# A change to a kernel

A Trainium2 kernel in raw Bass. Each change is traced through the code before it is run; then its result is given, and at the end why.

## The inputs

From the reference program:

~~~python
kernel_name = 'mk_adaln_ffn_d1_seqx_r8_534d3f'
~~~

The reference program's inputs, by name, type and shape:

~~~text
x: float32 [128, 32, 512]
cond_512: float32 [128, 64]
L0_cond_weights: float32 [4, 32, 32, 3]
L0_cond_biases: float32 [4, 32]
L0_cond_mod_w: float32 [4, 32, 64]
L0_cond_mod_b: float32 [4, 32]
L0_ffn_gate_w: float32 [16, 512]
L0_ffn_bias: float32 [16]
L0_ffn_Wg: float32 [16, 256, 512]
L0_ffn_Wu: float32 [16, 256, 512]
L0_ffn_Wd: float32 [16, 512, 256]
L0_ffn_Sg: float32 [256, 512]
L0_ffn_Su: float32 [256, 512]
L0_ffn_Sd: float32 [512, 256]
~~~

## The kernel

This version passes the check below. Parts that the changes do not touch are left out, as marked.

~~~python
from contextlib import ExitStack
import concourse.bass as bass
from concourse import mybir
P = 128
F32 = mybir.dt.float32
F32R = mybir.dt.float32r
BF16 = mybir.dt.bfloat16
I32 = mybir.dt.int32
U32 = mybir.dt.uint32
ALU = mybir.AluOpType
ACT = mybir.ActivationFunctionType
AX_X = mybir.AxisListType.X
def mk_adaln_ffn(nc, x, styleT, cw, cb, modT, mod_b, gateT, ebias, Wup, Wdn, Sup, Sdn, out):
    B, C, L = x.shape
    NL, _, _, K = cw.shape
    SD = styleT.shape[0]
    E, _, HC, I2 = Wup.shape
    I, H = I2 // 2, HC * P
    TOPK = 4
    T = B * C
    G = T // P
    NB = P // C
# ... lines 23 to 26 left out
    COLS = T // P
    PAD = 2 * P
    TAPS = (3, 6, 3, 6)
    TAP0 = (0, 3, 9, 12)
    NT = sum(TAPS)
    UP, SAME, DOWN, SQ = K, K + 1, K + 3, K + 6
    NM = K + 6
    Q = P // C
    W = 2 * L // Q
    SCALE = 1.0 / float(C * K * K) ** 0.5
    assert L == 512 and H == L and C * NB == P and 2 * I == 512 and NL == 4 and K == 3
# ... lines 38 to 43 stand in the diff
    with ExitStack() as ctx:
        def sb(name, shape, dt=F32):
            return ctx.enter_context(nc.sbuf_tensor(name, shape, dt))
        def sem(name):
            return ctx.enter_context(nc.semaphore(name))
        bank = [ctx.enter_context(nc.psum_tensor(f"bank{i}", [P, 512], F32)) for i in range(8)]
        ident = sb("ident", [P, P])
        tri = sb("tri", [P, P], BF16)
        ones = sb("ones", [P, P], BF16)
        iota_e = sb("iota_e", [P, E])
# ... lines 54 to 61 stand in the diff
        wsq = sb("wsq", [P, NL, C, K])
        big = sb("big", [P, NM + 4, Q, C])
        cwt = [sb("cwt_hi", [P, NM, P], F32R), sb("cwt_lo", [P, NM, P], F32R)]
        wsqt = sb("wsqt", [P, NL, P])
        modwt = sb("modwt", [SD, NL, NB, C])
        styt = sb("styt", [SD, B])
        modb = sb("modb", [P, NL])
        cbias = sb("cbias", [P, NL])
        s = sb("s", [P, NL, B])
        s2 = sb("s2", [P, NL, B])
        dv = sb("dv", [P, NL, B])
# ... lines 73 to 79 stand in the diff
        gnat = sb("gnat", [P, HC, E])
        gwt = sb("gwt", [P, HC, 2, E], F32R)
        all_lists = sb("all_lists", [P, E * COLS, 2])
        zrow = sb("zrow", [P, H])
# ... lines 84 to 95 left out
        t2 = sb("t2", [P, NB, W])
        t3 = sb("t3", [P, NB, W])
        t3f = sb("t3f", [P, NB])
        hrow = sb("hrow", [P, 2, NB, L // Q])
        orow = sb("orow", [P, 2, L])
        xt = [sb("xt_hi", [P, 2, HC, P], F32R), sb("xt_lo", [P, 2, HC, P], F32R)]
# ... lines 102 to 128 stand in the diff
        before = sb("before", [P, E + 1, E])
        iota_b = sb("iota_b", [P, E + 1], I32)
# ... lines 131 to 148 left out
        names = ("style_loaded taps_loaded bias_loaded gate_loaded iota_done consts_done dve_step taps_ready mats_ready wsqt_ready "
                 "s_psum diag_t wts_hi wts_lo dem_psum sqrt_done s_ready scales_ready "
                 "raw_loaded w_hi w_lo fill_written "
                 "x_loaded0 x_loaded1 base_loaded0 base_loaded1 x0_hi x0_lo "
# ... lines 153 to 159 stand in the diff
        S = {n: sem(n) for n in names}
        LANDS = {nc.gpsimd.engine: "pool", nc.scalar.engine: "act", nc.vector.engine: "dve", nc.tensor.engine: "pe"}
        def land(eng):
            eng.sem_inc(S[f"landed_{LANDS[eng.engine]}"], 1)
# ... lines 164 to 169 left out
        def lo_passes(pe, dst, terms, last=True):
# ... lines 171 to 177 left out
        def routed(eng, first_job, other_jobs):
# ... lines 179 to 181 left out
            with eng.Fori(0, turns) as p:
                first = eng.value_load(table[0:1, bass.ds(p * 2, 1), 2], min_val=0, max_val=JOBS)
                for u in range(2):
                    i = p * 2 + u
                    def one():
                        at = first_job(i, first, 1 - u)
# ... lines 188 to 198 left out
        def matrices(eng, blocks, copy):
            for q in blocks:
                rows = slice(C * q, C * q + C)
# ... lines 202 to 205 left out
                for at, many, l, back in ((SAME, 2, 2, q + 1), (DOWN, 3, 3, 2 * q)):
                    for m in range(many):
                        lo, hi = max(0, back - Q * m), min(Q, back - Q * m + TAPS[l])
                        if lo < hi:
                            tap = TAP0[l] + Q * m - back
                            r = copy(big[rows, at + m, lo:hi, :], mats[rows, tap + lo:tap + hi])
# ... lines 212 to 217 stand in the diff
            sp.dma_start(modwt[:], modT).then_inc(S["style_loaded"], 16)
            sp.dma_start(styt[:], styleT).then_inc(S["style_loaded"], 16)
            for q in range(Q):
                sp.dma_start(wnat[C * q:C * q + C].rearrange("o l i k -> o l (i k)"),
# ... lines 222 to 225 left out
            sp.dma_start(wdraw[:], Sdn).then_inc(S["raw_loaded"], 16)
            sp.dma_start(xraw[:, 1, :], x_rows[P:2 * P, :]).then_inc(S["x_loaded1"], 16)
# ... lines 228 to 235 stand in the diff
                if not (isinstance(g, int) and g == 0):
                    sp.wait_ge(S["l1_done"], g * 2)
                for q, (plane, src, dst) in enumerate(((1, 0, 1), (0, 0, 0), (1, 0, 0), (0, 1, 0))):
                    n = W - src - dst
                    for b in range(NB):
                        sp.dma_start(x1[C * q:C * q + C, :, b, dst:dst + n].bitcast(F32),
                                     x1p[C * b:C * b + C, :, plane, src:src + n].bitcast(F32)).then_inc(S["x1_stacked"], 16)
# ... lines 243 to 246 left out
            def body(g, par, k, head=False, tail=0):
                if tail < 2:
                    if tail < 1 or g < G - 1:
                        stack(g + 1)
                    if tail < 1 and not (isinstance(g, int) and g == G - 3):
                        sp.wait_ge(S["x0_hi"], g + 2)
                        sp.wait_ge(S["x0_lo"], g + 2)
                        sp.dma_start(xraw[:, 1 - par, :], x_rows[bass.ds(P * (g + 3), P), :]).then_inc(S[f"x_loaded{1 - par}"], 16)
                if not head:
                    sp.wait_ge(S["o_ready"], g)
                    sp.dma_start(out[bass.ds(P * (g - 1), P), :], orow[:, 1 - par, :]).then_inc(S[f"o_written{1 - par}"], 16)
                    if tail < 1:
                        sp.dma_start(xbase[:, 1 - par, :], x_rows[bass.ds(P * (g + 1), P), :]).then_inc(S[f"base_loaded{1 - par}"], 16)
                if tail < 2:
                    sp.wait_ge(S["h_ready"], g + 1)
                    for q in range(Q):
                        sp.dma_start(h_rows[bass.ds(P * g, P), q * (L // Q):(q + 1) * (L // Q)].rearrange("(b c) w -> c b w", b=NB),
                                     hrow[C * q:C * q + C, par]).then_inc(S[f"h_written{par}"], 16)
            def load_expert(number):
                sp.dma_start(wraw[:], Wup[bass.ds(number, 1)].rearrange("a p c i -> p (a c) i")).then_inc(S["raw_loaded"], 16)
                sp.dma_start(wdraw[:], Wdn[bass.ds(number, 1)].rearrange("a p c h -> p (a c) h")).then_inc(S["raw_loaded"], 16)
# ... lines 268 to 272 left out
            with sp.Fori(1, (G - 4) // 2) as it:
                for u in range(2):
                    body(it * 2 + (1 + u), (1 + u) % 2, None)
            body(G - 3, 1, None)
            body(G - 2, 0, None, tail=1)
# ... lines 278 to 285 stand in the diff
            with sp.Fori(0, experts) as i:
                sp.wait_ge(S["w_lo"], (i + 2) * (HC + IC))
                load_expert(sp.value_load(table[0:1, bass.ds(i + 1, 1), 0], min_val=0, max_val=E - 1))
            sp.wait_ge(S["raw_loaded"], (experts + 2) * 32)
            sp.sem_inc(S["landed_sp"], 1)
        @block.gpsimd
# ... lines 292 to 298 stand in the diff
            pool.memset(ones[:], 1.0).then_inc(S["iota_done"], 1)
            pool.wait_ge(S["iota_done"], 7)
            pool.affine_select(out=ident[:], in_=ident[:], compare_op=ALU.not_equal, fill=1.0, base=0,
# ... lines 302 to 321 stand in the diff
            pool.wait_ge(S["h_written1"], 16 * Q * (G // 2))
            def column(i):
                return pool.value_load(table[0:1, bass.ds(i, 1), 1], min_val=0, max_val=(E - 1) * COLS)
            def gather(u):
                pool.indirect_dma_start(out=xg[:, u, :], out_offset=None, in_=h_rows,
                                        in_offset=bass.IndirectOffsetOnAxis(ap=gid[:, u, :], axis=0)).then_inc(S[f"b_gathered{u}"], 16)
# ... lines 328 to 332 left out
            pool.wait_ge(S["o_written0"], 16 * (G // 2))
            pool.wait_ge(S["o_written1"], 16 * (G // 2))
            def add(u):
                pool.indirect_dma_start(out=out, out_offset=bass.IndirectOffsetOnAxis(ap=sid[:, u, :], axis=0),
                                        in_=yb[:, u, :], in_offset=None, compute_op=ALU.add).then_inc(S[f"b_added{u}"], 16)
# ... lines 338 to 349 left out
            def job(j, here, ahead):
                for u in range(2):
                    pool.wait_ge(S[f"b_gathered{u}"], 16 * (j + 1))
                    land(pool)
                    pool.tensor_copy(gid[:, u, :], all_ids[:, bass.ds(ahead + u, 1)]).then_inc(S["gather_id"], 1)
# ... lines 355 to 360 left out
                for u in range(2):
                    pool.tensor_copy(sid_next[:, u, :], all_ids[:, bass.ds(here + u, 1)]).then_inc(S["scatter_id"], 1)
# ... lines 363 to 365 left out
            with pool.Fori(0, experts) as i:
                here, ahead = column(i), column(i + 1)
                first = pool.value_load(table[0:1, bass.ds(i, 1), 2], min_val=0, max_val=JOBS)
                last = pool.value_load(table[0:1, bass.ds(i, 1), 4], min_val=0, max_val=JOBS - 1)
                with pool.If(first < last):
                    with pool.Fori(first, last) as j:
                        at = in_lists((j - first) * 2 + here, 0, E * COLS - 4)
# ... lines 373 to 381 left out
        def _(act):
# ... lines 383 to 388 left out
            for q in range(Q):
                act.dma_start(modb[C * q:C * q + C, :], mod_b.rearrange("l c -> c l"), allow_slow_non_contiguous=True).then_inc(S["bias_loaded"], 16)
                act.dma_start(cbias[C * q:C * q + C, :], cb.rearrange("l c -> c l"), allow_slow_non_contiguous=True).then_inc(S["bias_loaded"], 16)
            act.dma_start(biasrow[:], ebias.rearrange("(a e) -> a e", a=1).broadcast_to([P, E])).then_inc(S["bias_loaded"], 16)
            act.wait_ge(S["taps_ready"], 1)
            matrices(act, range(Q // 2, Q), lambda dst, src: act.activation(dst, src, ACT.Copy)).then_inc(S["mats_ready"], 1)
            for n, (src, at, m) in enumerate(MATRICES):
                act.wait_ge(S["diag_t"], n + 1) if src is not None else act.wait_ge(S["mats_ready"], 2)
                act.activation(cwt[0][:, at:at + m, :].rearrange("p t m -> p (t m)"), of_matrices(src, at, m),
                               ACT.Copy).then_inc(S["wts_hi"], 1)
            def first_in(g, par, k):
                act.wait_ge(S[f"x_loaded{par}"], 16 * (k + 1))
                land(act)
                act.activation(x0[0][:, 1:L + 1], xraw[:, par, :], ACT.Copy, scale=own[:, 0, bass.ds(g, 1)]).then_inc(S["x0_hi"], 1)
            def evac(g, samples, src, dst, l, done):
                for n, b in enumerate(samples):
                    r = act.activation(dst[:, n], src[:, n], ACT.Identity, scale=cA[:, l, bass.ds(g * NB + b, 1)],
                                       bias=cB[:, l, bass.ds(g * NB + b, 1)])
                r.then_inc(done, 1)
            def layer0(g):
                act.wait_ge(S["l0_done"], g + 1)
                if not (isinstance(g, int) and g == 0):
                    act.wait_ge(S["x1_ready"], g * 2)
# ... lines 412 to 418 stand in the diff
                    act.wait_ge(S["xt_t"], g)
                    act.activation(xt[0][:, 0].rearrange("p q (b c) -> p q b c", b=NB),
                                   bank[5][:].rearrange("p (b q c) -> p q b c", b=NB, q=Q), ACT.Copy).then_inc(S["xt_hi"], 1)
                if tail < 1:
                    layer0(g + 1)
                if tail < 2:
                    for ph in range(2):
                        act.wait_ge(S["l1_done"], g * 2 + (ph + 1))
                        if stage:
                            act.wait_ge(S["x2_ready"], g * 4 - 2 + 2 * ph)
# ... lines 429 to 434 left out
                if stage:
# ... lines 436 to 438 left out
                    act.activation(sg[:, 0, :], bank[6][:, 0:I], ACT.Sigmoid).then_inc(S["sg_ready"], 1)
                for ph in range(2):
# ... lines 441 to 443 left out
                    if tail < 2:
                        act.wait_ge(S["l2_done"], g * 2 + (ph + 1))
                        if stage:
                            act.wait_ge(S["x3_ready"], g * 4 - 2 + 2 * ph)
# ... lines 448 to 458 stand in the diff
                        act.wait_ge(S[f"h_written{par}"], k[0] * (16 * Q))
                        act.wait_ge(S["xt_t"], g - 1)
                    land(act)
                    evac(g, range(NB), bank[1][:].rearrange("p (b w) -> p b w", b=NB), hrow[:, par], 3, S["h_ready"])
# ... lines 463 to 470 left out
            layer0(0)
            first_in(1, 1, 0)
# ... lines 473 to 485 stand in the diff
                act.wait_ge(S["b_xt_t"], j * 2 + (u + 1))
                act.activation(xt[0][:, u].rearrange("p c t -> p (c t)"), bank[4 + u][:], ACT.Copy).then_inc(S["b_xt_hi"], 1)
            for u in range(2):
                turned_in(0, u)
            def job(j, ahead, b):
# ... lines 491 to 493 left out
                def gate(u):
                    act.wait_ge(S["b_up"], j * 2 + (u + 1))
                    act.activation(sg[:, u, :], bank[u][:, 0:I], ACT.Sigmoid).then_inc(S["b_sg"], 1)
# ... lines 497 to 517 left out
        def _(dve):
            count = [0]
            def link(ins):
                ins.then_inc(S["dve_step"], 1)
                count[0] += 1
                dve.wait_ge(S["dve_step"], count[0])
            flat = lambda a: a.rearrange("p l i k -> p (l i) k")
            dve.memset(zrow[:], 0.0)
            dve.memset(epsb[:], 1e-8)
            dve.memset(big[:].rearrange("p t b c -> p (t b c)"), 0.0)
            for a in range(2):
                dve.memset(x0[a][:, 0:L + 2:L + 1].bitcast(F32), 0.0)
# ... lines 530 to 536 stand in the diff
                            pad_i[:].rearrange("p (n a) -> p n a", n=1).broadcast_to([P, E * COLS // 2, 2]))
            link(dve.tensor_copy(iota_e[:], iota_ei[:]))
            dve.tensor_copy(tok[:], tok_i[:])
            dve.tensor_scalar(region[:], iota_e[:], float(T), None, ALU.mult)
            link(dve.tensor_scalar(thresh[:], iota_e[:], float(JOB), None, ALU.mult))
# ... lines 542 to 544 left out
            dve.memset(tsum[:], 0.0).then_inc(S["consts_done"], 1)
            def owns(n, a):
                for b in range(NB):
                    rows = slice(C * b, C * b + C)
                    r = dve.tensor_copy(own[rows, n, :], a[rows, 0, :].rearrange("p (g b) -> p g b", b=NB)[:, :, b])
                return r
            dve.wait_ge(S["taps_loaded"], 16 * Q)
# ... lines 552 to 571 left out
            ins = dve.reduce_sum(mats[:, NT:NT + 4, :].rearrange("p l i -> p (l i)"), flat(wsq[:]), AX_X)
            link(ins)
            dve.memset(tsum[:], 0.0).then_inc(S["taps_ready"], 1)
            matrices(dve, range(Q // 2), dve.tensor_copy).then_inc(S["mats_ready"], 1)
            dve.wait_ge(S["s_psum"], 1)
            dve.wait_ge(S["bias_loaded"], 16 * (2 * Q + 1))
# ... lines 578 to 583 left out
            for n, (src, at, m) in enumerate(MATRICES):
                dve.wait_ge(S["wts_hi"], n + 1)
                dve.tensor_tensor(cwt[1][:, at:at + m, :].rearrange("p t m -> p (t m)"), of_matrices(src, at, m),
                                  cwt[0][:, at:at + m, :].rearrange("p t m -> p (t m)").bitcast(F32), ALU.subtract).then_inc(S["wts_lo"], 1)
            def first_in(g, par, k):
                dve.wait_ge(S["x0_hi"], g + 1)
                dve.scalar_tensor_tensor(out=x0[1][:, 1:L + 1], in0=xraw[:, par, :], scalar=own[:, 0, bass.ds(g, 1)],
                                         in1=x0[0][:, 1:L + 1].bitcast(F32), op0=ALU.mult, op1=ALU.subtract).then_inc(S["x0_lo"], 1)
# ... lines 592 to 601 left out
            link(inverse(2))
            stt(out=cA[:, 1, :], in0=s[:, 1, :], scalar=SCALE, in1=s[:, 2, :], op0=ALU.mult, op1=ALU.mult)
            stt(out=cA[:, 2, :], in0=d[:, 2, :], scalar=SCALE, in1=s[:, 3, :], op0=ALU.mult, op1=ALU.mult)
            dve.tensor_scalar(cA[:, 3, :], d[:, 3, :], SCALE, None, ALU.mult)
# ... lines 606 to 612 stand in the diff
            def weights_lo(n, b, c):
                dst = wup[b][1][:, c, :] if c < HC else wdn[b][1][:, c - HC, :]
# ... lines 615 to 618 left out
            base = [count[0], 0, None]
            def step(ins):
                base[1] += 1
                ins.then_inc(S["dve_step"], 1)
                dve.wait_ge(S["dve_step"], base[0] + base[1] if base[2] is None else base[2] + base[1])
            def minus(lo, src, hi):
                return dve.tensor_tensor(lo, src, hi.bitcast(F32), ALU.subtract)
            def layer0(g):
                dve.wait_ge(S["t1_ready"], g + 1)
                if not (isinstance(g, int) and g == 0):
                    dve.wait_ge(S["x1_stacked"], g * (16 * Q * NB))
# ... lines 630 to 649 stand in the diff
                    dve.tensor_tensor(turned(xt[1]), bank[5][:].rearrange("p (b q c) -> p q b c", b=NB, q=Q),
# ... lines 651 to 664 stand in the diff
                if stage:
                    dve.wait_ge(S["sg_ready"], g)
                    step(dve.tensor_tensor(z[:, 0, :], sg[:, 0, :], bank[6][:, 0:I], ALU.mult))
                    dve.tensor_tensor(z[:, 0, :], z[:, 0, :], bank[6][:, I:2 * I], ALU.mult).then_inc(S["z_ready"], 1)
                for ph in range(2):
# ... lines 670 to 673 left out
                    if tail < 2:
                        two = slice(2 * ph, 2 * ph + 2)
# ... lines 676 to 681 left out
                        dve.wait_ge(S["t3_ready"], g * 2 + (ph + 1))
# ... lines 683 to 688 left out
                        dve.wait_ge(S["x3_ready"], g * 4 + (2 * ph + 1))
                        if ph == 1:
                            minus(x3[1][half, 1, :, 0], t3f[half], x3[0][half, 1, :, 0])
# ... lines 692 to 717 stand in the diff
                    dve.wait_ge(S["down_done"], g)
                    dve.wait_ge(S[f"base_loaded{1 - par}"], (k + 1) * 16)
                    if not (early and g < 3):
                        dve.wait_ge(S[f"o_written{1 - par}"], k * 16)
                    dve.tensor_tensor(orow[:, 1 - par, :], xbase[:, 1 - par, :], bank[5][:], ALU.add).then_inc(S["o_ready"], 1)
            assert P * E * COLS == P << 9 and COLS * P == T and P == 1 << 7
            layer0(0)
# ... lines 725 to 742 stand in the diff
            rows = lambda a: a.rearrange("p (a e) -> p a e", a=1).broadcast_to([P, E + 1, E])
            dve.tensor_copy(cnt[:, 1:E], bank[7][:, 1:E])
            link(dve.tensor_scalar(cnt[:, 0:1], bank[7][:, 0:1], 1.0, None, ALU.max))
            link(dve.tensor_tensor(over[:], wide(cnt[:]), thresh[:].rearrange("p (a m) -> p a m", a=1).broadcast_to([P, E, E]), ALU.is_gt))
# ... lines 747 to 780 left out
            dve.memset(tsum[:], 0.0).then_inc(S["b_zt_lo"], 2)
# ... lines 782 to 784 left out
            def job(j, ahead, b, at):
# ... lines 786 to 788 left out
                def glu(u):
                    dve.wait_ge(S["b_sg"], j * 2 + (u + 1))
                    dve.tensor_tensor(z[:, u, :], sg[:, u, :], bank[u][:, 0:I], ALU.mult).then_inc(S["dve_step"], 1)
                    dve.wait_ge(S["dve_step"], j * 2 + (count[0] + u + 1))
                    dve.tensor_tensor(z[:, u, :], z[:, u, :], bank[u][:, I:2 * I], ALU.mult).then_inc(S["b_z"], 1)
# ... lines 794 to 797 left out
                def weighted(u):
                    dve.wait_ge(S["b_down"], j * 2 + (u + 1))
                    dve.wait_ge(S[f"b_added{u}"], 16 * (j + 2))
                    dve.tensor_scalar(yb[:, u, :], bank[6 + u][:], all_lists[:, bass.ds(at + u, 1), 1], None,
                                      ALU.mult).then_inc(S["b_y"], 1)
# ... lines 803 to 815 left out
            def first_job(i, first, b):
                at = dve.value_load(table[0:1, bass.ds(i, 1), 1], min_val=0, max_val=(E - 1) * COLS)
# ... lines 818 to 824 left out
        def _(pe):
# ... lines 826 to 829 left out
            pe.wait_ge(S["iota_done"], 9)
# ... lines 831 to 839 left out
            def up(u, b):
# ... lines 841 to 847 left out
            def layer0(g):
# ... lines 849 to 854 left out
                hi_passes(pe, bank[0][:], same)
                pe.wait_ge(S["x0_lo"], g + 1)
# ... lines 857 to 874 stand in the diff
                        pe.wait_ge(S["o_ready"], g - 1)
                    for c in range(HC):
                        r = pe.transpose(bank[5][:, P * c:P * c + P], hrow[:, 1 - par, c, :], ident[:])
                    r.then_inc(S["xt_t"], 1)
                if tail < 2:
# ... lines 880 to 885 left out
                    for ph in range(2):
# ... lines 887 to 889 left out
                        pe.wait_ge(S["x1_stacked"], (g + 1) * (16 * Q * NB))
                        hi_passes(pe, dst, terms)
                        lo_passes(pe, dst, terms).then_inc(S["l1_done"], 1)
                if stage:
# ... lines 894 to 900 left out
                    lo_passes(pe, bank[6][:], up(0, 0)).then_inc(S["up_done"], 1)
                if tail < 2:
                    if stage:
                        pe.wait_ge(S["t3_ready"], g * 2)
                    for ph in range(2):
# ... lines 906 to 910 left out
                        pe.wait_ge(S["x2_ready"], g * 4 + (2 * ph + 1))
                        if ph == 1:
                            hi_passes(pe, bank[1][:, 0:NB], first)
                        hi_passes(pe, dst, terms)
                        pe.wait_ge(S["x2_ready"], g * 4 + (2 * ph + 2))
                        if ph == 1:
                            lo_passes(pe, bank[1][:, 0:NB], first)
# ... lines 918 to 925 stand in the diff
                        pe.wait_ge(S["t1_ready"], g + 2)
                    elif not (early and g == 1):
                        pe.wait_ge(S["logit_ready"], g - 1)
# ... lines 929 to 939 left out
                if tail < 2:
                    pe.wait_ge(S["t2_ready"], g * 2 + 1)
                    dst = bank[1][:].rearrange("p (b w) -> p b w", b=NB)
                    terms = [columns(DOWN, P, lambda a: x3[a][:, 1, :, 0:W // 2]),
                             columns(DOWN + 1, P, lambda a: x3[a][:, 0, :, 1:W // 2 + 1]),
                             columns(DOWN + 2, P, lambda a: x3[a][:, 1, :, 1:W // 2 + 1])]
                    pe.wait_ge(S["x3_ready"], g * 4 + 3)
                    hi_passes(pe, dst, terms)
# ... lines 948 to 965 stand in the diff
                    pe.wait_ge(S["o_ready"], G)
                else:
# ... lines 968 to 974 left out
            def job(j, ahead, b):
# ... lines 976 to 981 left out
                lo_passes(pe, bank[0][:], up(0, b)).then_inc(S["b_up"], 1)
# ... lines 983 to 987 left out
                lo_passes(pe, bank[1][:], up(1, b)).then_inc(S["b_up"], 1)
# ... lines 989 to 1009 left out
def _laid_out(inputs):
# ... lines 1011 to 1013 left out
    NB = P // x.shape[1]
    E, I, H = Wg.shape
    up = lambda g, u: np.concatenate([g, u], -2).swapaxes(-1, -2).reshape(*g.shape[:-2], P, H // P, 2 * I)
# ... lines 1017 to 1032 left out
def kernel(**inputs):
# ... lines 1034 to 1043 left out
    B, C, L = inputs["x"].shape
# ... lines 1045 to 1048 left out
~~~

## The check

Each version is built for the chip and then run in the instruction-level simulator with its race detector on. The run must end, and the outputs must be finite and agree with the reference within bounds. A version can fail by a data race, a semaphore race, a deadlock, NaN or inf, wrong values, a read of memory that it has not written, or a refusal by the build. The simulator fills memory that was never written with NaN and refuses most reads of bytes that still belong to an earlier tile.

## Change 1, to the kernel above

~~~diff
--- before.py
+++ after.py
@@ -38,6 +38,10 @@
     JOBS = TOPK * T // JOB + E
     BK = (1 / 8, 3 / 8, 3 / 8, 1 / 8)
     UPK = tuple(2 * b for b in BK)
+    R = 4
+    ROUNDS = G // R - 1
+    LAST = R * ROUNDS
+    assert G % R == 0 and R % 2 == 0
     x_rows = x.rearrange("b c l -> (b c) l")
     h_rows = nc.dram_tensor("h_rows", [T + PAD, H], F32, kind="Internal").ap()
     lists = nc.dram_tensor("lists", [P * E * COLS, 2], F32, kind="Internal").ap()
@@ -54,8 +58,8 @@
         iota_ei = sb("iota_ei", [P, E], I32)
         region = sb("region", [P, E])
         thresh = sb("thresh", [P, E])
-        tok = sb("tok", [P, 1])
-        tok_i = sb("tok_i", [P, 1], I32)
+        tok = sb("tok", [P, R])
+        tok_i = sb("tok_i", [P, R], I32)
         pad_i = sb("pad_i", [P, 2], I32)
         wnat = sb("wnat", [P, NL, C, K])
         mats = sb("mats", [P, NT + 4, C])
@@ -73,7 +77,7 @@
         d = sb("d", [P, NL, B])
         cA = sb("cA", [P, NL, B])
         cB = sb("cB", [P, NL, B])
-        edge = sb("edge", [P, B])
+        edge = sb("edge", [P, B, 2])
         own = sb("own", [P, 3, G])
         epsb = sb("epsb", [P, 1])
         biasrow = sb("biasrow", [P, E])
@@ -102,27 +106,26 @@
         sg = sb("sg", [P, 2, I])
         z = sb("z", [P, 2, I])
         zt = [sb("zt_hi", [P, 2, IC, P], F32R), sb("zt_lo", [P, 2, IC, P], F32R)]
-        logit = sb("logit", [P, E])
-        lpart = sb("lpart", [P, E])
-        sig = sb("sig", [P, E])
-        sc = sb("sc", [P, E])
-        top = sb("top", [P, 8])
-        topi = sb("topi", [P, 8], U32)
-        topf = sb("topf", [P, TOPK])
-        tsum = sb("tsum", [P, 1])
-        tsum2 = sb("tsum2", [P, 1])
-        trec = sb("trec", [P, 1])
-        hot = sb("hot", [P, TOPK, E])
-        mask = sb("mask", [P, E], BF16)
-        cum = sb("cum", [P, 2, E], BF16)
-        pos = sb("pos", [P, E])
-        hotpos = sb("hotpos", [P, TOPK, E])
-        key = sb("key", [P, TOPK])
-        key_i = sb("key_i", [P, TOPK], I32)
-        lane_i = sb("lane_i", [P, TOPK], I32)
-        col_i = sb("col_i", [P, TOPK], I32)
-        place = sb("place", [P, 2, TOPK], I32)
-        entry = sb("entry", [P, 2, TOPK, 2])
+        logit = sb("logit", [P, R, E])
+        sig = sb("sig", [P, R, E])
+        sc = sb("sc", [P, R, E])
+        top = sb("top", [P, R, 8])
+        topi = sb("topi", [P, R, 8], U32)
+        topf = sb("topf", [P, R, TOPK])
+        tsum = sb("tsum", [P, R])
+        tsum2 = sb("tsum2", [P, R])
+        trec = sb("trec", [P, R])
+        hot = sb("hot", [P, R, TOPK, E])
+        mask = sb("mask", [P, R + 1, E], BF16)
+        msum = sb("msum", [P, E], BF16)
+        pos = sb("pos", [P, R, E])
+        hotpos = sb("hotpos", [P, R, TOPK, E])
+        key = sb("key", [P, R, TOPK])
+        key_i = sb("key_i", [P, R, TOPK], I32)
+        lane_i = sb("lane_i", [P, R, TOPK], I32)
+        col_i = sb("col_i", [P, R, TOPK], I32)
+        place = sb("place", [P, 3, R, TOPK], I32)
+        entry = sb("entry", [P, 3, R, TOPK, 2])
         cnt = sb("cnt", [P, E])
         over = sb("over", [P, E, E])
         njobs = sb("njobs", [P, E])
@@ -153,7 +156,7 @@
                  "l0_done l1_done l2_done l3_done t1_ready t2_ready t3_ready h_ready "
                  "x1_ready x1_stacked x2_ready x3_ready xt_t xt_hi xt_lo up_done sg_ready z_ready "
                  "logits_done sig_ready mask_ready prefix_done place_ready zt_t zt_hi zt_lo down_done "
-                 "o_ready h_written0 h_written1 o_written0 o_written1 scattered0 scattered1 "
+                 "o_ready h_written0 h_written1 o_written0 o_written1 scattered scattered0 scattered1 "
                  "lists_loaded count_done table_ready ids_ready logit_ready "
                  "gather_id b_gathered0 b_gathered1 b_xt_t b_xt_hi b_xt_lo b_up b_sg b_z b_zt_t b_zt_hi b_zt_lo "
                  "b_down b_y scatter_id b_added0 b_added1 landed_pool landed_act landed_dve landed_pe landed_sp").split()
@@ -212,6 +215,10 @@
             return r
         def of_matrices(src, at, m):
             return big[:, at:at + m].rearrange("p t q c -> p (t q c)") if src is None else bank[src][:, 0:m * P]
+        def scored(g, u):
+            if isinstance(g, int):
+                return 1 if g > LAST else R if g >= R and g % R == 0 else 0
+            return R if u == 0 else 0
         block = ctx.enter_context(nc.Block())
         @block.sync
         def _(sp):
@@ -228,8 +235,7 @@
             for g in range(2):
                 sp.dma_start(xbase[:, g, :], x_rows[P * g:P * g + P, :]).then_inc(S[f"base_loaded{g}"], 16)
             sp.wait_ge(S["consts_done"], 1)
-            for n in range(PAD // P):
-                sp.dma_start(h_rows[T + P * n:T + P * n + P, :], zrow[:]).then_inc(S["fill_written"], 16)
+            sp.dma_start(h_rows[T:T + P, :], zrow[:]).then_inc(S["fill_written"], 16)
             sp.dma_start(lists.rearrange("(p n) w -> p n w", p=P), all_lists[:]).then_inc(S["fill_written"], 16)
             def stack(g):
                 sp.wait_ge(S["x1_ready"], g * 2 + 2)
@@ -278,8 +284,9 @@
             sp.dma_start(xbase[:, 1, :], x_rows[P * (G - 1):P * G, :]).then_inc(S["base_loaded1"], 16)
             body(G - 1, 1, None, tail=1)
             body(G, 0, None, tail=2)
-            sp.wait_ge(S["scattered0"], 16 * TOPK * (G // 2))
-            sp.wait_ge(S["scattered1"], 16 * TOPK * (G // 2))
+            sp.wait_ge(S["scattered"], 16 * TOPK * R * ROUNDS + 16)
+            for par in range(2):
+                sp.wait_ge(S[f"scattered{par}"], 16 * TOPK * (R // 2))
             sp.dma_start(all_lists[:], lists.rearrange("(p n) w -> p n w", p=P)).then_inc(S["lists_loaded"], 16)
             sp.wait_ge(S["table_ready"], 1)
             experts = sp.value_load(meta[0:1, 1:2], min_val=1, max_val=E)
@@ -292,7 +299,7 @@
         def _(pool):
             pool.iota(iota_ei[:], pattern=[[1, E]], base=0, channel_multiplier=0).then_inc(S["iota_done"], 1)
             pool.iota(iota_b[:], pattern=[[1, E + 1]], base=0, channel_multiplier=0).then_inc(S["iota_done"], 1)
-            pool.iota(tok_i[:], pattern=[[0, 1]], base=0, channel_multiplier=1).then_inc(S["iota_done"], 1)
+            pool.iota(tok_i[:], pattern=[[P, R]], base=0, channel_multiplier=1).then_inc(S["iota_done"], 1)
             pool.iota(pad_i[:], pattern=[[P, 2]], base=T, channel_multiplier=1).then_inc(S["iota_done"], 1)
             pool.memset(ident[:], 0.0).then_inc(S["iota_done"], 1)
             pool.memset(tri[:], 1.0).then_inc(S["iota_done"], 1)
@@ -302,20 +309,23 @@
                                pattern=[[-1, P]], channel_multiplier=1).then_inc(S["iota_done"], 1)
             pool.affine_select(out=tri[:], in_=tri[:], compare_op=ALU.is_gt, fill=0.0, base=0,
                                pattern=[[1, P]], channel_multiplier=-1).then_inc(S["iota_done"], 1)
-            pool.wait_ge(S["fill_written"], 16 * (PAD // P + 1))
+            pool.wait_ge(S["fill_written"], 16 * 2)
+            pool.dma_start(h_rows[T + P:T + 2 * P, :], zrow[:]).then_inc(S["scattered"], 16)
             assert PAD // P == 2
             for n in range(PAD // P):
                 pool.dma_start(out[T + P * n:T + P * n + P, :], zrow[:]).then_inc(S[f"b_added{n}"], 16)
-            def scatter(g, par):
-                pool.wait_ge(S["place_ready"], g + 1)
+            def scatter(number, home, groups, done):
+                pool.wait_ge(S["place_ready"], number)
                 land(pool)
-                for k in range(TOPK):
-                    pool.indirect_dma_start(
-                        out=lists, out_offset=bass.IndirectOffsetOnAxis(ap=place[:, par, k:k + 1], axis=0),
-                        in_=entry[:, par, k, :], in_offset=None).then_inc(S[f"scattered{par}"], 16)
-            with pool.Fori(0, G // 2) as it:
-                for u in range(2):
-                    scatter(it * 2 + u, u)
+                for r in range(groups):
+                    for k in range(TOPK):
+                        pool.indirect_dma_start(
+                            out=lists, out_offset=bass.IndirectOffsetOnAxis(ap=place[:, home, r, k:k + 1], axis=0),
+                            in_=entry[:, home, r, k, :], in_offset=None).then_inc(S[done], 16)
+            with pool.Fori(0, ROUNDS) as it:
+                scatter(it + 1, 2, R, "scattered")
+            for r in range(R):
+                scatter(ROUNDS + r + 1, r % 2, 1, f"scattered{r % 2}")
             pool.wait_ge(S["table_ready"], 1)
             pool.wait_ge(S["ids_ready"], 1)
             pool.wait_ge(S["h_written0"], 16 * Q * (G // 2))
@@ -412,7 +422,7 @@
                 land(act)
                 act.activation(t1[:], bank[0][:].rearrange("p (w two) -> p two w", two=2), ACT.Identity,
                                scale=own[:, 1, bass.ds(g, 1)], bias=own[:, 2, bass.ds(g, 1)]).then_inc(S["t1_ready"], 1)
-            def body(g, par, k, tail=0):
+            def body(g, u, par, k, tail=0):
                 early = isinstance(g, int)
                 stage = not (early and g == 0)
                 if stage:
@@ -448,11 +458,10 @@
                         land(act)
                         evac(g, (2 * ph, 2 * ph + 1), bank[3 + ph][:].rearrange("p (b w) -> p b w", b=2),
                              t3[:, 2 * ph:2 * ph + 2, :], 2, S["t3_ready"])
-                if stage:
+                many = scored(g, u)
+                if many:
                     act.wait_ge(S["logit_ready"], g)
-                    if not (early and g == 1):
-                        act.wait_ge(S["mask_ready"], g - 1)
-                    act.activation(sig[:], logit[:], ACT.Sigmoid).then_inc(S["sig_ready"], 1)
+                    act.activation(sig[:, 0:many], logit[:, 0:many], ACT.Sigmoid).then_inc(S["sig_ready"], 1)
                 if tail < 2:
                     act.wait_ge(S["l3_done"], g + 1)
                     if not (early and g < 2):
@@ -473,13 +482,13 @@
             for c in range(HC + IC):
                 weights_hi(0, 0, c)
             act.wait_ge(S["scales_ready"], 2)
-            for g in range(3):
-                body(g, g % 2, (g // 2, (g + 1) // 2))
-            with act.Fori(0, (G - 6) // 2) as it:
-                body(it * 2 + 3, 1, (it + 1, it + 2))
-                body(it * 2 + 4, 0, (it + 2, it + 2))
-            for g in range(G - 3, G + 1):
-                body(g, g % 2, (g // 2, (g + 1) // 2), tail=max(0, g - G + 2))
+            for g in range(R):
+                body(g, 0, g % 2, (g // 2, (g + 1) // 2))
+            with act.Fori(0, ROUNDS - 1) as it:
+                for u in range(R):
+                    body(it * R + (R + u), u, u % 2, (it * (R // 2) + (R + u) // 2, it * (R // 2) + (R + u + 1) // 2))
+            for g in range(LAST, G + 1):
+                body(g, 0, g % 2, (g // 2, (g + 1) // 2), tail=max(0, g - G + 2))
             for c in range(HC + IC):
                 weights_hi(1, 1, c)
             def turned_in(j, u):
@@ -530,7 +539,8 @@
                 dve.memset(x1[:, a, :, 0:W:W - 1].bitcast(F32), 0.0)
                 dve.memset(x2[a][:, :, W:W + 2].bitcast(F32), 0.0)
                 dve.memset(x3[a][:, 1, :, 0:1].bitcast(F32), 0.0)
-            link(dve.memset(cum[:].rearrange("p a e -> p (a e)"), 0.0))
+            dve.memset(edge[:].rearrange("p b w -> p (b w)"), 0.0)
+            link(dve.memset(mask[:, R, :], 0.0))
             dve.wait_ge(S["iota_done"], 9)
             link(dve.memset(all_lists[:].rearrange("p n w -> p (n w)"), 0.0))
             dve.tensor_copy(all_lists[:, :, 0].rearrange("p (n a) -> p n a", a=2),
@@ -606,7 +616,10 @@
             dve.tensor_scalar(cB[:, 1, :], s[:, 2, :], cbias[:, 1:2], sum(UPK), ALU.mult, ALU.mult)
             dve.tensor_scalar(cB[:, 2, :], s[:, 3, :], cbias[:, 2:3], None, ALU.mult)
             dve.tensor_scalar(cB[:, 3, :], ones[:, 0:B], cbias[:, 3:4], None, ALU.mult)
-            link(dve.tensor_scalar(edge[:], s[:, 2, :], cbias[:, 1:2], -UPK[0], ALU.mult, ALU.mult))
+            for q, w in ((0, 0), (Q - 1, 1)):
+                rows = slice(C * q, C * q + C)
+                r = dve.tensor_scalar(edge[rows, :, w], s[rows, 2, :], cbias[rows, 1:2], -UPK[0], ALU.mult, ALU.mult)
+            link(r)
             dve.memset(tsum[:], 0.0).then_inc(S["scales_ready"], 1)
             dve.wait_ge(S["wts_hi"], len(MATRICES) + 1)
             dve.tensor_tensor(gwt[:, :, 1, :], gnat[:], gwt[:, :, 0, :].bitcast(F32), ALU.subtract).then_inc(S["wts_lo"], 1)
@@ -630,20 +643,53 @@
                 dve.tensor_copy(x1p[:, 0], t1[:]).then_inc(S["x1_ready"], 1)
                 dve.wait_ge(S["x1_ready"], g * 2 + 1)
                 minus(x1p[:, 1], t1[:], x1p[:, 0]).then_inc(S["x1_ready"], 1)
-            def body(g, par, k, tail=0):
+            across = lambda a, n: a.rearrange("p r (a e) -> p r a e", a=1).broadcast_to([P, a.shape[1], n, a.shape[2]])
+            every = lambda a, n: a.rearrange("p (a e) -> p a e", a=1).broadcast_to([P, n, a.shape[1]])
+            def choose(number, many):
+                dve.wait_ge(S["sig_ready"], number)
+                step(dve.tensor_tensor(sc[:, 0:many], sig[:, 0:many], every(biasrow[:], many), ALU.add))
+                land(dve)
+                for r in range(many):
+                    ins = dve.max(top[:, r], sc[:, r])
+                step(ins)
+                dve.reduce_sum(tsum[:, 0:many], top[:, 0:many, 0:TOPK], AX_X)
+                for r in range(many):
+                    ins = dve.max_index(topi[:, r], top[:, r], sc[:, r])
+                step(ins)
+            def mark(home, scatters, many):
+                step(dve.tensor_copy(topf[:, 0:many], topi[:, 0:many, 0:TOPK]))
+                dve.tensor_scalar(tsum2[:, 0:many], tsum[:, 0:many], 1e-20, None, ALU.add)
+                step(dve.tensor_tensor(hot[:, 0:many].rearrange("p r k e -> p (r k) e"), every(iota_e[:], many * TOPK),
+                                       topf[:, 0:many].rearrange("p r (k a) -> p (r k) a", a=1).broadcast_to([P, many * TOPK, E]), ALU.is_equal))
+                dve.reciprocal(trec[:, 0:many], tsum2[:, 0:many])
+                with nc.allow_low_precision(reason="zeros and ones"):
+                    dve.reduce_sum(mask[:, 0:many], hot[:, 0:many].rearrange("p r k e -> p r e k"), AX_X).then_inc(S["mask_ready"], 1)
+                if scatters is not None:
+                    dve.wait_ge(S[scatters[0]], scatters[1])
+                step(dve.tensor_copy(entry[:, home, 0:many, :, 0], tok[:, 0:many].rearrange("p (r a) -> p r a", a=1).broadcast_to([P, many, TOPK])))
+                dve.tensor_tensor(entry[:, home, 0:many, :, 1], top[:, 0:many, 0:TOPK],
+                                       trec[:, 0:many].rearrange("p (r a) -> p r a", a=1).broadcast_to([P, many, TOPK]), ALU.mult)
+                dve.tensor_scalar(tok[:], tok[:], float(P * many), None, ALU.add)
+            def settle(number, home, many):
+                dve.wait_ge(S["prefix_done"], number)
+                with nc.allow_low_precision(reason="counts up to the number of groups"):
+                    if many == R:
+                        step(dve.reduce_sum(msum[:], mask[:, 0:R].rearrange("p r e -> p e r"), AX_X))
+                        dve.tensor_tensor(mask[:, R, :], mask[:, R, :], msum[:], ALU.add)
+                    else:
+                        dve.tensor_tensor(mask[:, R, :], mask[:, R, :], mask[:, 0, :], ALU.add)
+                step(dve.tensor_tensor(pos[:, 0:many], bank[7][:, 0:many * E].rearrange("p (r e) -> p r e", r=many),
+                                       every(region[:], many), ALU.add))
+                step(dve.tensor_tensor(hotpos[:, 0:many], hot[:, 0:many], across(pos[:, 0:many], TOPK), ALU.mult))
+                step(dve.reduce_sum(key[:, 0:many], hotpos[:, 0:many], AX_X))
+                step(dve.tensor_copy(key_i[:, 0:many], key[:, 0:many]))
+                dve.tensor_scalar(lane_i[:, 0:many], key_i[:, 0:many], P - 1, 9, ALU.bitwise_and, ALU.logical_shift_left)
+                step(dve.tensor_scalar(col_i[:, 0:many], key_i[:, 0:many], 7, None, ALU.logical_shift_right))
+                land(dve)
+                dve.tensor_tensor(place[:, home, 0:many], lane_i[:, 0:many], col_i[:, 0:many], ALU.add).then_inc(S["place_ready"], 1)
+            def body(g, it, u, par, k, tail=0):
                 early = isinstance(g, int)
                 stage = tail < 3 and not (early and g == 0)
-                if not (early and g < 2):
-                    dve.wait_ge(S["prefix_done"], g - 1)
-                    dve.tensor_tensor(cum[:, 1 - par, :], cum[:, par, :], mask[:], ALU.add)
-                    step(dve.tensor_tensor(pos[:], bank[7][:, 0:E], region[:], ALU.add))
-                    step(dve.tensor_tensor(hotpos[:], hot[:], pos[:].rearrange("p (a e) -> p a e", a=1).broadcast_to([P, TOPK, E]), ALU.mult))
-                    step(dve.reduce_sum(key[:], hotpos[:], AX_X))
-                    step(dve.tensor_copy(key_i[:], key[:]))
-                    dve.tensor_scalar(lane_i[:], key_i[:], P - 1, 9, ALU.bitwise_and, ALU.logical_shift_left)
-                    step(dve.tensor_scalar(col_i[:], key_i[:], 7, None, ALU.logical_shift_right))
-                    land(dve)
-                    dve.tensor_tensor(place[:, par, :], lane_i[:], col_i[:], ALU.add).then_inc(S["place_ready"], 1)
                 if stage:
                     dve.wait_ge(S["xt_hi"], g)
                     turned = lambda a: a[:, 0].rearrange("p q (b c) -> p q b c", b=NB)
@@ -651,14 +697,17 @@
                                       turned(xt[0]).bitcast(F32), ALU.subtract).then_inc(S["xt_lo"], 1)
                 if tail < 1:
                     layer0(g + 1)
+                if early and g > LAST:
+                    last = g - LAST
+                    settle(ROUNDS + last - 1, *((2, R) if last == 1 else (last % 2, 1)))
+                elif not early and u == 2:
+                    settle(it + 1, 2, R)
                 if tail < 2:
                     for ph in range(2):
                         dve.wait_ge(S["t2_ready"], g * 2 + (ph + 1))
                         two = slice(2 * ph, 2 * ph + 2)
-                        for q, w in ((0, 0), (Q - 1, W - 1)):
-                            at = t2[C * q:C * q + C, two, w]
-                            r = dve.tensor_tensor(at, at, edge[C * q:C * q + C, bass.ds(g * NB + 2 * ph, 2)], ALU.add)
-                        step(r)
+                        ends = t2[:, two, 0:W:W - 1]
+                        step(dve.tensor_tensor(ends, ends, edge[:, bass.ds(g * NB + 2 * ph, 2), :], ALU.add))
                         dve.tensor_copy(x2[0][:, two, 0:W], t2[:, two, :]).then_inc(S["x2_ready"], 1)
                         dve.wait_ge(S["x2_ready"], g * 4 + (2 * ph + 1))
                         minus(x2[1][:, two, 0:W], t2[:, two, :], x2[0][:, two, 0:W]).then_inc(S["x2_ready"], 1)
@@ -692,26 +741,20 @@
                         minus(planes[1], turned, planes[0]).then_inc(S["x3_ready"], 1)
                 if stage:
                     dve.wait_ge(S["logits_done"], g)
-                    step(dve.tensor_copy(lpart[:], bank[0][:, E:2 * E]))
-                    dve.tensor_tensor(logit[:], bank[0][:, 0:E], lpart[:], ALU.add).then_inc(S["logit_ready"], 1)
-                    dve.wait_ge(S["sig_ready"], g)
-                    step(dve.tensor_tensor(sc[:], sig[:], biasrow[:], ALU.add))
-                    land(dve)
-                    step(dve.max(top[:], sc[:]))
-                    dve.reduce_sum(tsum[:], top[:, 0:TOPK], AX_X)
-                    step(dve.max_index(topi[:], top[:], sc[:]))
-                    dve.tensor_scalar(tsum2[:], tsum[:], 1e-20, None, ALU.add)
-                    step(dve.tensor_copy(topf[:], topi[:, 0:TOPK]))
-                    dve.reciprocal(trec[:], tsum2[:])
-                    step(dve.tensor_tensor(hot[:], iota_e[:].rearrange("p (a e) -> p a e", a=1).broadcast_to([P, TOPK, E]),
-                                           topf[:].rearrange("p (k a) -> p k a", a=1).broadcast_to([P, TOPK, E]), ALU.is_equal))
-                    with nc.allow_low_precision(reason="zeros and ones"):
-                        dve.reduce_sum(mask[:], hot[:].rearrange("p k e -> p e k"), AX_X).then_inc(S["mask_ready"], 1)
-                    if not (early and g < 3):
-                        dve.wait_ge(S[f"scattered{1 - par}"], k * (16 * TOPK))
-                    dve.tensor_scalar(entry[:, 1 - par, :, 1], top[:, 0:TOPK], trec[:], None, ALU.mult)
-                    step(dve.tensor_copy(entry[:, 1 - par, :, 0], tok[:].broadcast_to([P, TOPK])))
-                    dve.tensor_scalar(tok[:], tok[:], float(P), None, ALU.add)
+                    seat = (g - 1) % R if early else (u - 1) % R
+                    dve.reduce_sum(logit[:, 0 if early and g > LAST else seat], bank[0][:, 0:2 * E].rearrange("p (a e) -> p e a", a=2),
+                                   AX_X).then_inc(S["logit_ready"], 1)
+                if early and g >= LAST:
+                    last = g - LAST
+                    choose(ROUNDS + last, 1 if last else R)
+                    if last:
+                        mark((last - 1) % 2, (f"scattered{(last - 1) % 2}", 16 * TOPK) if last > 2 else None, 1)
+                    else:
+                        mark(2, ("scattered", 16 * TOPK * R * (ROUNDS - 1) + 16), R)
+                elif not early and u == 0:
+                    choose(it + 1, R)
+                elif not early and u == 1:
+                    mark(2, ("scattered", it * (16 * TOPK * R) + 16), R)
                 if tail < 1 and not (early and g == G - 2):
                     first_in(g + 2, par, None)
                 if stage:
@@ -725,18 +768,18 @@
             first_in(1, 1, None)
             for c in range(HC + IC):
                 weights_lo(0, 0, c)
-            for g in range(3):
-                body(g, g % 2, (g - 1) // 2)
+            for g in range(R):
+                body(g, None, 0, g % 2, (g - 1) // 2)
             start, base[1] = base[0] + base[1], 0
-            per_group = 19
-            with dve.Fori(0, (G - 6) // 2) as it:
-                base[2] = it * (2 * per_group) + start
-                body(it * 2 + 3, 1, it + 1)
-                assert base[1] == per_group, base[1]
-                body(it * 2 + 4, 0, it + 1)
-            base[:] = [start + (G - 6) * per_group, 0, None]
-            for g in range(G - 3, G + 2):
-                body(g, g % 2, (g - 1) // 2, tail=max(0, g - G + 2))
+            per_turn = 40
+            with dve.Fori(0, ROUNDS - 1) as it:
+                base[2] = it * per_turn + start
+                for u in range(R):
+                    body(it * R + (R + u), it, u, u % 2, it * (R // 2) + (R + u - 1) // 2)
+            assert base[1] == per_turn, base[1]
+            base[:] = [start + (ROUNDS - 1) * per_turn, 0, None]
+            for g in range(LAST, G + 2):
+                body(g, None, 0, g % 2, (g - 1) // 2, tail=max(0, g - G + 2))
             count[0] = base[0] + base[1]
             dve.wait_ge(S["count_done"], 1)
             wide = lambda a: a.rearrange("p (i a) -> p i a", a=1).broadcast_to([P, a.shape[1], E])
@@ -857,18 +900,28 @@
                 lo_passes(pe, bank[0][:], same).then_inc(S["l0_done"], 1)
             def columns(m, rows, data):
                 return [w[0:rows, m, :] for w in cwt], [data(a) for a in range(2)], True
-            def body(g, par, tail=0):
+            def body(g, it, u, tail=0):
                 early = isinstance(g, int)
                 stage = tail < 3 and not (early and g == 0)
+                par = u % 2
+                many, number = 0, None
+                if early and g > LAST:
+                    many, number = R if g == LAST + 1 else 1, ROUNDS + g - LAST - 1
+                elif not early and u == 2:
+                    many, number = R, it + 1
                 if tail < 1:
                     if not (early and g < 2):
                         pe.wait_ge(S["logit_ready"], g - 1)
                     layer0(g + 1)
-                if not (early and g < 2):
-                    pe.wait_ge(S["mask_ready"], g - 1)
+                if many:
+                    pe.wait_ge(S["mask_ready"], number)
                     pe.wait_ge(S["zt_lo"], g - 1)
-                    pe.matmul(bank[7][:, 0:E], tri[:], mask[:], start=True, stop=False)
-                    pe.matmul(bank[7][:, 0:E], ones[:], cum[:, par, :], start=False, stop=True).then_inc(S["prefix_done"], 1)
+                    pe.matmul(bank[7][:, 0:many * E], tri[:], mask[:, 0:many], start=True, stop=False)
+                    for r in range(many):
+                        if r:
+                            pe.matmul(bank[7][:, r * E:many * E], ones[:], mask[:, 0:many - r], start=False, stop=False)
+                        ins = pe.matmul(bank[7][:, r * E:r * E + E], ones[:], mask[:, R], start=False, stop=r == many - 1)
+                    ins.then_inc(S["prefix_done"], 1)
                 if stage:
                     pe.wait_ge(S["h_ready"], g)
                     if not (early and g == 1):
@@ -918,8 +971,8 @@
                         lo_passes(pe, dst, terms).then_inc(S["l2_done"], 1)
                 if stage:
                     pe.wait_ge(S["z_ready"], g)
-                    if not (early and g == 1):
-                        pe.wait_ge(S["place_ready"], g - 1)
+                    if many:
+                        pe.wait_ge(S["place_ready"], number)
                     turn_z(0, bank[7]).then_inc(S["zt_t"], 1)
                 if stage:
                     if tail < 1:
@@ -948,18 +1001,15 @@
                     pe.wait_ge(S["x3_ready"], g * 4 + 4)
                     lo_passes(pe, dst, terms).then_inc(S["l3_done"], 1)
             layer0(0)
-            for g in range(3):
-                body(g, g % 2)
-            with pe.Fori(0, (G - 6) // 2) as it:
-                body(it * 2 + 3, 1)
-                body(it * 2 + 4, 0)
-            body(G - 3, 1)
-            body(G - 2, 0)
-            body(G - 1, 1, tail=1)
-            body(G, 0, tail=2)
-            body(G + 1, 1, tail=3)
-            pe.wait_ge(S["place_ready"], G)
-            pe.matmul(bank[7][:, 0:E], ones[:], cum[:, G % 2, :], start=True, stop=True).then_inc(S["count_done"], 1)
+            for g in range(R):
+                body(g, None, g)
+            with pe.Fori(0, ROUNDS - 1) as it:
+                for u in range(R):
+                    body(it * R + (R + u), it, u)
+            for g in range(LAST, G + 2):
+                body(g, None, g, tail=max(0, g - G + 2))
+            pe.wait_ge(S["place_ready"], ROUNDS + R)
+            pe.matmul(bank[7][:, 0:E], ones[:], mask[:, R], start=True, stop=True).then_inc(S["count_done"], 1)
             def turn_in(j, u):
                 pe.wait_ge(S[f"b_gathered{u}"], 16 * (j + 1))
                 if isinstance(j, int):
~~~

### Trace

1. Hunks in order.
 - Constants: `R = 4`, `ROUNDS = G // R - 1`, `LAST = R * ROUNDS`.
 - Tiles: `tok` becomes [P, R], `edge` [P, B, 2]; routing tiles gain an R axis; `place`/`entry` get 3 homes; `cum` and `lpart` go; `msum` and `mask[:, R]` come.
 - Semaphores: `scattered` is added. `scored(g, u)` is new.
 - SP: one zero fill instead of two; list load waits on `scattered` and both `scattered{par}`.
 - Pool: `tok_i` iota; second zero fill moved here; `scatter` by rounds, then four singles.
 - ACT: sigmoid only where `scored` is nonzero; loop of R groups per turn.
 - DVE setup: memsets of `edge` and `mask[:, R]`; edge rows written per q.
 - DVE body: `choose`, `mark`, `settle` replace the per-group routing; `per_turn = 40`.
 - PE: prefix over `many` groups in bank 7; count from `mask[:, R]`.

2. Zero fill. Pool waits `fill_written` 32, then writes `h_rows[T + P:T + 2 * P]` and adds 16 to `scattered`. SP's two remaining fills give exactly 32. `zrow` is ready because SP waited for `consts_done` before those fills. The final SP wait, `16 * TOPK * R * ROUNDS + 16`, includes this fill's 16, and gathers come after `ids_ready`, so the pad rows are written before use.

3. Scatter counts. First `mark` in the loop waits `it * 256 + 16` = 16 at it = 0. Can a scatter DMA meet it early? Round 1's scatters need `place_ready` 1, which follows that `mark`, so only the fill can supply the 16. At it = 1 the wait is 272, the complete first round plus the fill. At `g == LAST` it is 256(ROUNDS-1)+16, again everything issued so far. The singles use homes 0, 1, 0, 1; `last` = 3 and 4 wait 64 on their home, the one earlier group there. The totals at SP are 2 groups of 64 each = `16 * TOPK * (R // 2)`. All are full totals.

4. Prefix in bank 7. `tri` × `mask[:, 0:many]` starts the whole range; for r = 1..3, `ones` × `mask[:, 0:many - r]` adds mask j to block j+r; each block also gets `mask[:, R]`. Block 3 receives masks 0, 1, 2 and the running total, as an exclusive prefix should. One start covers all columns that later matmuls touch, so the accumulate bits are set. The DVE changes `mask[:, R]` only after `prefix_done`.

5. Same-engine reads on the DVE. `sc`, the last `max`, the last `max_index`, `topf`, `hot`, `entry` 0, `msum`, `pos`, `hotpos`, `key`, `key_i` and `col_i` are stepped. `tsum2` precedes the stepped `hot` before `reciprocal` reads it; `trec` precedes the stepped `entry` copy before it is read. `tok` is increased only after the stepped copy out of it. `mask[:, R]` is stepped past by `pos`. Each unstepped result has a later stepped instruction before its reader.

6. Does 40 match? Old per group: 19, of which visible are 5 (place), 2 (edge), 1 (sg), 1 (lpart), 6 (top to entry) = 15, so 4 are in left-out lines. New per group: 2 + 1 + 4 = 7, four groups 28; `settle` with R has 6, `choose` 3, `mark` 3. Sum 40, as asserted.

7. Edge add. `t2[:, two, 0:W:W - 1]` picks columns 0 and W-1; `edge` is zero except the first block's column 0 and the last block's column 1. The tensors agree at [P, 2, 2], and both start at partition 0. Adding zero elsewhere leaves values alone.

8. Logits. Group g-1 goes to seat (g-1) % 4; seats 0..3 are filled at g = 4k+1..4k+4, and `choose` falls at u = 0, right after seat 3. Is seat 0 overwritten before ACT reads it? The overwrite at u = 1 follows `choose`, which waited for `sig_ready`. The reduction over `(a e) -> e a` reads one PSUM tensor, which a VectorE instruction may take.

9. `sig_ready` increments on ACT. The first bodies, g = 0..3: `scored` gives 0. Loop: once per turn at u = 0, ROUNDS-1 in all. `range(LAST, G + 1)`: g = LAST gives R (1 increment); LAST+1..G, four groups, 1 each. The total is ROUNDS - 1 + 1 + 4 = ROUNDS + 4. Each increment sits on the one `act.activation(sig...)` under `if many:`.

10. `sig_ready` waits on the DVE. `choose(number, ...)` begins `dve.wait_ge(S["sig_ready"], number)`. Loop: 1..ROUNDS-1. At g = LAST: ROUNDS. At LAST+1..G: ROUNDS+1..ROUNDS+4. The DVE's own last loop is `range(LAST, G + 2)`, so it also runs g = G+1, with tail = 3. There `stage` is false, and the logits reduction is skipped. What about the choice? The line is `if early and g >= LAST:`, at the same indentation as `if stage:`, not within it. G+1 is an int and exceeds LAST, so last = 5 and `choose(ROUNDS + 5, 1)` is issued.

11. Could anything raise `sig_ready` to ROUNDS+5? ACT's body loop stops at G and no other printed line increments it. The old code placed its wait under `if stage:`, with `stage = tail < 3`, so the drain body G+1 never ran the choice; the move took that guard away. In the drain body, `settle(ROUNDS + 4, 1, 1)` comes first and completes: PE supplies `prefix_done` ROUNDS+4 in its own g = G+1 body. Then the DVE halts at the wait. Between these stand left-out lines, but the repeated `tail`/`stage` guards show each part being skipped separately, with no printed exit from the body.

12. Consequence: the DVE never reaches `dve.wait_ge(S["count_done"], 1)` or the table code. SP waits for `table_ready`, as does Pool, for ever. PE does finish `count_done`, since `place_ready` reaches ROUNDS+R, but that frees nobody.

13. PE turn in bank 7: `turn_z` waits `place_ready` for `number` when `many`; in other groups no prefix is written, and the last `settle` was already awaited. This is ordered.

14. Weighing: the routing arithmetic, counts and bank use hold up. The one fault is the extra `choose` at g = G+1, which waits for `sig_ready` ROUNDS+5 when only ROUNDS+4 are ever given. It is certain on every schedule, and precedes any output comparison. The forecast is a hang.

Verdict before the run: it deadlocks (chance of passing: 4 in 100).

### Result

The version deadlocked.

~~~text
DeadlockException: Deadlock detected!
simulate(): machine quiescent with 8 timeline(s) still parked — deadlock:
  The program has branches, so an instruction said to be still to come may never run.
  Core 0: DVE is stuck at I-3521 (TensorTensor, kernel.py:650): sig_ready (Sem147) is 11 and must be >= 12. Everything found on this core that adds to it has run; ACT I-1993 (Activation, kernel.py:464) is the last in program order.
  Core 0: PE is stuck at I-5357 (EventSemaphore, just before kernel.py:1020): w_lo (Sem120) is 6 and must be >= 12. DVE I-3578 (TensorTensor, kernel.py:631) would add 1, but comes 39 instructions after I-3521, where DVE is stuck; 17 more instructions would add to it.
  Core 0: ACT is stuck at I-2002 (Activation, kernel.py:496): b_xt_t (Sem171) is 0 and must be >= 1. PE I-5361 (Matmult, kernel.py:1020) would add 1, but comes 4 instructions after I-5357, where PE is stuck; 9 more instructions would add to it.
  Core 0: PL is stuck at I-575 (EventSemaphore, just before kernel.py:339): table_ready (Sem165) is 0 and must be >= 1. DVE I-3576 (TensorCopy, kernel.py:813) would add 1, but comes 38 instructions after I-3521, where DVE is stuck.
  Core 0: SP is stuck at I-387 (TensorLoad, kernel.py:292): table_ready (Sem165) is 0 and must be >= 1. DVE I-3576 (TensorCopy, kernel.py:813) would add 1, but comes 38 instructions after I-3521, where DVE is stuck.
~~~

## Trying a fix

Steps 10 and 11 found this fault. The message's DVE line agrees: sig_ready is 11, which is ROUNDS + 4, and must be >= 12, the ROUNDS + 5 of the drain body's choose. The PE, ACT, PL and SP stops all follow from it.

~~~diff
--- before.py
+++ after.py
@@ -745,5 +745,5 @@
                     dve.reduce_sum(logit[:, 0 if early and g > LAST else seat], bank[0][:, 0:2 * E].rearrange("p (a e) -> p e a", a=2),
                                    AX_X).then_inc(S["logit_ready"], 1)
-                if early and g >= LAST:
+                if early and LAST <= g <= G:
                     last = g - LAST
                     choose(ROUNDS + last, 1 if last else R)
~~~

The DVE then issues choose and mark for g = LAST to G, matching the ROUNDS + 4 sigmoids, and the drain body keeps only the last settle, home 1. The loop's step count of 40 is untouched, and count[0] is taken after the last bodies. The remaining risk is a race or wrong values in the list and expert part, which the hang kept from running; the printed counts, homes and seats there agree. Chance of passing: 87 in 100.

The patched version passed the check.

The run confirms that the bound `LAST <= g <= G` cures the deadlock: the program ends and its outputs agree with the reference; it was not run on a chip. The patch skips only the `choose` and `mark` of the drain body, which has no group to score, so it adds no wait and takes back no part of the change. Moving the branch inside the printed `if stage:` block above it should serve as well.

## Why change 1 failed

A wait for at least a count can pass only if the increments issued can reach that count. The original kernel kept `dve.wait_ge(S["sig_ready"], g)` under `if stage:`, so the drain body never reached it. A chip would hang too (not run); the Trainium skill's page on debugging hangs lists unsatisfiable semaphore waits as a cause.

The trace in hindsight. One step is too general: step 8 puts group g-1 in seat (g-1) % 4, but for g > LAST the line `logit[:, 0 if early and g > LAST else seat]` writes seat 0. Its conclusion still holds, because the `choose` before each such overwrite has waited for `sig_ready`. Steps 9 to 11 hold and decided the case. Step 6 recounts to 7 × 4 + 6 + 3 + 3 = 40, taking 4 steps per group from left-out lines by way of the old count of 19. Step 11 also relied on no left-out line adding to `sig_ready` or leaving the body; the message confirms that all found increments had run. Step 12 named SP and Pool as parked and left out PE at `w_lo` and ACT at `b_xt_t`, which wait downstream. The patched version differs in one condition, so its pass settles the doubts over prefix, scatter counts and seats for the simulator.

To carry over. When per-group work in a software-pipelined loop is regrouped and moved out of a guarded block, count its semaphore increments and waits over each engine's own loop range, drain bodies included, and check that the old guard went with it.
